# A change to a kernel

A Trainium2 kernel in Tile for eight cores. Each change is traced through the code before it is run; then its result is given, and at the end why.

## The inputs

From the reference program:

~~~python
kernel_name = 'mk_conv_seq_d2_conv_nchw512_2d7994'
~~~

The reference program's inputs, by name, type and shape, before any split over the cores:

~~~text
x: bfloat16 [8, 512, 32, 32]
L0_conv_gn_w: bfloat16 [512]
L0_conv_gn_b: bfloat16 [512]
L0_conv_qkv_w: bfloat16 [1536, 512]
L0_conv_out_w: bfloat16 [512, 512]
L0_conv_out_b: bfloat16 [512]
L1_conv_gn_scale: bfloat16 [512]
L1_conv_gn_bias: bfloat16 [512]
L1_conv_wq: bfloat16 [512, 512]
L1_conv_bq: bfloat16 [512]
L1_conv_wk: bfloat16 [512, 512]
L1_conv_bk: bfloat16 [512]
L1_conv_wv: bfloat16 [512, 512]
L1_conv_bv: bfloat16 [512]
L1_conv_wp: bfloat16 [512, 512]
L1_conv_bp: bfloat16 [512]
~~~

## The kernel

This version passes the check below.

~~~python
import concourse.bass as bass
import concourse.tile as tile
from concourse import mybir
from concourse.libnrt import PhysicalAddress, logical_to_physical_core_id, get_dma_mask_from_physical
BF = mybir.dt.bfloat16
F32 = mybir.dt.float32
I32 = mybir.dt.int32
ET = mybir.EngineType
ACT = mybir.ActivationFunctionType
OP = mybir.AluOpType
AX = mybir.AxisListType
C = 512
N = 1024
SCALE = float(C) ** -0.5
LO, HI = 1e-18, 1e18
def input_shard_spec():
    return {"x": (("core_a", "core_b", "hbm"), None, None, None)}
def kernel(tc, ins, outs):
    nc = tc.nc
    out = outs[0]
    ov = out.rearrange("b (t p) h w -> b p t (h w)", p=128)
    vcopy = nc.vector.tensor_copy
    acopy = nc.scalar.copy
    with tc.sbuf_pool(name="keep", bufs=1) as kp, tc.sbuf_pool(name="ptp", bufs=2) as ptp, \
            tc.sbuf_pool(name="small", bufs=3) as sm, \
            tc.psum_pool(name="psS", bufs=3) as psS, tc.psum_pool(name="psM", bufs=2) as psM, \
            tc.manual_schedule(engines={ET.PE}):
        l0_cm = tc.sbuf_pool(name="l0", bufs=1)
        lp0 = l0_cm.__enter__()
        def mm(dt=F32, n=512):
            return psM.tile([128, n], dt, tag="mm", name="mm")
        def st():
            return psS.tile([128, 2, 512], F32, tag="s", name="s")
        x = lp0.tile([128, 4, N], BF, name="x")
        xv = ins["x"][0].rearrange("(t p) h w -> p t (h w)", p=128)
        prg = lp0.tile([8, 128], BF, name="prg")
        prm = lp0.tile([24, 128], BF, name="prm")
        names = ["L0_conv_gn_w", "L0_conv_gn_b", "L0_conv_out_b", "L1_conv_gn_scale", "L1_conv_gn_bias",
                 "L1_conv_bq", "L1_conv_bv", "L1_conv_bp"]
        def load_row(dst, nm):
            nc.gpsimd.dma_start(out=dst, in_=ins[nm].rearrange("(t p) -> t p", p=128))
        for k in range(2):
            load_row(prg[4 * k:4 * k + 4, :], names[k])
        wqkv = lp0.tile([128, 3, 4, C], BF, name="wqkv")
        qv = ins["L0_conv_qkv_w"].rearrange("(p h t r) c -> t h r p c", p=4, h=2, t=3, r=64)
        nc.sync.dma_start(out=x[:, 0, :], in_=xv[:, 0, :])
        nc.scalar.dma_start(out=x[:, 3, :], in_=xv[:, 3, :])
        nc.sync.dma_start(out=x[:, 1, :], in_=xv[:, 1, :])
        nc.scalar.dma_start(out=x[:, 2, :], in_=xv[:, 2, :])
        ident = kp.tile([128, 128], BF, name="ident")
        ident_f = kp.tile([128, 128], F32, name="ident_f")
        gmat = kp.tile([128, 8, 16], F32, name="gmat")
        nc.gpsimd.memset(ident_f[:], 1.0)
        nc.gpsimd.affine_select(out=ident_f[:], in_=ident_f[:], compare_op=OP.is_equal, fill=0.0, base=0,
                                pattern=[[-1, 128]], channel_multiplier=1)
        nc.gpsimd.tensor_copy(ident[:], ident_f[:])
        gmat2 = kp.tile([128, 8, 16], F32, name="gmat2")
        nc.gpsimd.memset(gmat[:], 1.0 / 16.0)
        nc.gpsimd.affine_select(out=gmat[:], in_=gmat[:], compare_op=OP.is_ge, fill=0.0, base=0,
                                pattern=[[-16, 8], [0, 16]], channel_multiplier=1)
        nc.gpsimd.affine_select(out=gmat[:], in_=gmat[:], compare_op=OP.is_ge, fill=0.0, base=15,
                                pattern=[[16, 8], [0, 16]], channel_multiplier=-1)
        nc.gpsimd.tensor_scalar(gmat2[:], gmat[:], 0.5, None, OP.mult)
        gm = [g[:].rearrange("p a b -> p (a b)") for g in (gmat, gmat2)]
        for k in range(6):
            load_row(prm[4 * k:4 * k + 4, :], names[k + 2])
        for t in (1, 0, 2):
            for h in range(2):
                nc.sync.dma_start(out=wqkv[64 * h:64 * h + 64, t, :, :], in_=qv[t, h])
        wq1 = lp0.tile([128, 4, C], BF, name="wq1")
        wk1 = lp0.tile([128, 4, C], BF, name="wk1")
        wv1 = lp0.tile([128, 4, C], BF, name="wv1")
        for tl, nm in ((wq1, "L1_conv_wq"), (wk1, "L1_conv_wk"), (wv1, "L1_conv_wv")):
            nc.sync.dma_start(out=tl[:], in_=ins[nm].rearrange("(t p) c -> p t c", p=128))
        woT = lp0.tile([128, 4, C], BF, name="woT")
        wpT = lp0.tile([128, 4, C], BF, name="wpT")
        for tl, nm in ((woT, "L0_conv_out_w"), (wpT, "L1_conv_wp")):
            nc.sync.dma_start_transpose(out=tl[:], in_=ins[nm][:, :])
        mhalf = kp.tile([128, 4], F32, name="mhalf")
        nc.gpsimd.memset(mhalf[:], -0.5)
        ones = kp.tile([128, 128], F32, name="ones")
        nc.gpsimd.memset(ones[:], 1.0)
        one_b = kp.tile([128, 1], BF, name="one_b")
        nc.gpsimd.memset(one_b[:], 1.0)
        junk = kp.tile([128, N], BF, name="junk")
        def stats_dve(mv, t, src):
            n = src.free_size() // 512
            b6 = sm.tile([128, n, 6], F32, tag=f"b6{n}", name="b6", bufs=4)
            for k in range(n):
                nc.vector.bn_stats(b6[:, k, :], src[:, k * 512:k * 512 + 512])
            nc.vector.bn_aggr(mv[:, 0:2, t], b6[:])
        def stats_sq(mv, sl):
            m2 = sm.tile([128, 4], F32, tag="msq", name="msq")
            nc.vector.tensor_tensor(m2[:, sl], mv[:, 0, sl], mv[:, 0, sl], OP.mult)
            nc.vector.tensor_tensor(mv[:, 1, sl], mv[:, 1, sl], m2[:, sl], OP.add)
        def stats_act(mv, t, src, n):
            nc.scalar.activation(junk[:, 0:n], src, ACT.Identity, scale=1.0 / n, accum_out=mv[:, 0, t:t + 1])
            nc.scalar.activation(junk[:, 0:n], src, ACT.Square, scale=float(n) ** -0.5, accum_out=mv[:, 1, t:t + 1])
        def group_norm(mvs, eps, gw, gb, nm):
            gp = mm()
            for k, mv in enumerate(mvs):
                nc.tensor.matmul(gp[:, 0:8], lhsT=gm[len(mvs) - 1], rhs=mv[:].rearrange("p a b -> p (a b)"),
                                 start=k == 0, stop=k == len(mvs) - 1)
            m2 = sm.tile([128, 4], F32, name="m2" + nm, tag="m2")
            nc.scalar.activation(m2[:], gp[:, 0:4], ACT.Square)
            var = sm.tile([128, 4], F32, name="var" + nm, tag="var")
            nc.vector.scalar_tensor_tensor(var[:], gp[:, 4:8], eps, m2[:], OP.add, OP.subtract)
            mw = sm.tile([128, 4], F32, name="mw" + nm, tag="mw")
            nc.vector.tensor_tensor(mw[:], gp[:, 0:4], pv[:, gw:gw + 4], OP.mult)
            rs = sm.tile([128, 4], F32, name="rs" + nm, tag="rs")
            nc.vector.tensor_scalar(var[:], var[:], eps, None, OP.max)
            nc.gpsimd.tensor_tensor(rs[:], var[:], mhalf[:], OP.pow)
            a = kp.tile([128, 4], F32, name="a" + nm)
            nc.vector.tensor_tensor(mw[:], rs[:], mw[:], OP.mult)
            nc.vector.tensor_tensor(a[:], rs[:], pv[:, gw:gw + 4], OP.mult)
            b = kp.tile([128, 4], F32, name="b" + nm)
            nc.vector.tensor_tensor(b[:], pv[:, gb:gb + 4], mw[:], OP.subtract)
            return a, b
        def normalize(dst, src, a, b, sl):
            for t in range(4):
                if t != 3:
                    nc.vector.tensor_scalar(dst[:, t, sl], src[:, t, sl], a[:, t:t + 1], b[:, t:t + 1], OP.mult, OP.add)
                else:
                    nc.scalar.activation(dst[:, t, sl], src[:, t, sl], ACT.Identity, scale=a[:, t:t + 1], bias=b[:, t:t + 1])
        H = [slice(0, 512), slice(512, 1024)]
        mv0 = kp.tile([128, 2, 4], F32, name="mv0")
        stats_act(mv0, 3, x[:, 3, :], N)
        for t in (0, 1, 2):
            stats_dve(mv0, t, x[:, t, :])
        stats_sq(mv0, slice(0, 3))
        pv = kp.tile([128, 32], F32, name="pv")
        pvb = kp.tile([128, 32], BF, name="pvb")
        G0W, G0B, O0B, G1W, G1B, BQ, BV, BP = [4 * k for k in range(8)]
        h0 = lp0.tile([128, 4, N], BF, name="h0")
        def transpose_rows(dst, src, evac):
            tp = psM.tile([128, 4, 128], BF, tag="mm", name="tp")
            for ct in range(4):
                nc.tensor.transpose(tp[:, ct, :], src[:, ct * 128:ct * 128 + 128], ident[:])
            evac(dst, tp[:])
        wT = lp0.tile([128, 3, 4, C], BF, name="wT")
        def tr_qkv(t, p, evac):
            transpose_rows(wT[:, t, :, p * 128:p * 128 + 128], wqkv[:, t, p, :], evac)
        qT = lp0.tile([128, 4, N], BF, name="qT")
        kT = lp0.tile([128, 4, N], BF, name="kT")
        vA = lp0.tile([128, 8, 8, 65], BF, name="vA")
        nc.gpsimd.memset(vA[:, :, :, 64:65], 1.0)
        oN = lp0.tile([128, 8, C], BF, name="oN")
        oT = lp0.tile([128, 4, N], BF, name="oT")
        rinv0 = kp.tile([128, 8, 2, 4], F32, name="rinv0")
        def proj_qk(t, p, ih):
            dst = (qT, kT)[t]
            ps = mm()
            for ct in range(4):
                nc.tensor.matmul(ps[:], lhsT=wT[:, t, ct, p * 128:p * 128 + 128], rhs=h0[:, ct, H[ih]],
                                 start=ct == 0, stop=ct == 3)
            vcopy(dst[:, p, H[ih]], ps[:])
        def proj_v(jt):
            ps = mm()
            for ct in range(4):
                nc.tensor.matmul(ps[:], lhsT=h0[:, ct, jt * 128:jt * 128 + 128], rhs=wT[:, 2, ct, :],
                                 start=ct == 0, stop=ct == 3)
            vcopy(vA[:, jt, :, 0:64], ps[:].rearrange("p (h d) -> p h d", h=8))
        pts = {}
        def scores(p, ih, jts):
            if (p, ih) not in pts:
                pts[p, ih] = ptp.tile([128, 2, 8, 512], BF, tag="pt", name="pt")
            pt = pts[p, ih]
            ss = []
            for jt in jts:
                s = st()
                ss.append(s)
                for h in range(2):
                    nc.tensor.matmul(s[:, h, :], lhsT=kT[64 * h:64 * h + 64, p, jt * 128:jt * 128 + 128],
                                     rhs=qT[64 * h:64 * h + 64, p, H[ih]], start=True, stop=True)
            for s, jt in zip(ss, jts):
                nc.scalar.activation(pt[:, :, jt, :], s[:], ACT.Exp, scale=SCALE)
        def attend(p, ih, h):
            pt = pts[p, ih]
            hd = 2 * p + h
            ps = psM.tile([128, 4, 65], F32, tag="mm", name="av")
            for it in range(4):
                for jt in range(8):
                    nc.tensor.matmul(ps[:, it, :], lhsT=pt[:, h, jt, it * 128:it * 128 + 128],
                                     rhs=vA[:, jt, hd, :], start=jt == 0, stop=jt == 7)
            rv = rinv0[:, hd, ih, :]
            nc.vector.reciprocal(rv, ps[:, :, 64])
            nc.vector.tensor_tensor(oN[:, ih * 4:ih * 4 + 4, hd * 64:hd * 64 + 64], ps[:, :, 0:64],
                                    rv.unsqueeze(2).to_broadcast([128, 4, 64]), OP.mult)
        def otrans(p, ih):
            tp = psM.tile([128, 4, 128], BF, tag="mm", name="otp")
            for it in range(4):
                nc.tensor.transpose(tp[:, it, :], oN[:, ih * 4 + it, p * 128:p * 128 + 128], ident[:])
            vcopy(oT[:, p, H[ih]], tp[:].rearrange("p a b -> p (a b)"))
        A = kp.tile([128, 4, C], BF, name="A")
        BT = kp.tile([128, 4, C], BF, name="BT")
        def fold(dst, cts, l, r):
            ps = st()
            for u, ct in enumerate(cts):
                for o in range(4):
                    nc.tensor.matmul(ps[:, u, :], lhsT=l[:, o, ct * 128:ct * 128 + 128], rhs=r[:, o, :], start=o == 0, stop=o == 3)
            acopy(dst[:, cts[0]:cts[-1] + 1, :], ps[:, 0:len(cts), :])
        x1 = kp.tile([128, 4, N], BF, name="x1")
        mv1 = [kp.tile([128, 2, 4], F32, name=f"mv1_{k}") for k in range(2)]
        def out_proj(d, ih):
            ps = mm()
            for p in range(4):
                nc.tensor.matmul(ps[:], lhsT=woT[:, p, d * 128:d * 128 + 128], rhs=oT[:, p, H[ih]], start=p == 0, stop=p == 3)
            nc.vector.scalar_tensor_tensor(x1[:, d, H[ih]], ps[:], pv[:, O0B + d:O0B + d + 1], x[:, d, H[ih]], OP.add, OP.add)
            if d < 2 + ih:
                stats_act(mv1[ih], d, x1[:, d, H[ih]], 512)
            else:
                stats_dve(mv1[ih], d, x1[:, d, H[ih]])
            if d == 3:
                stats_sq(mv1[ih], slice(2 + ih, 4))
        def check_sums():
            r = rinv0[:].rearrange("p a b c -> p (a b c)")
            ge = sm.tile([128, 64], F32, name="ge", bufs=1)
            nc.vector.tensor_scalar(ge[:], r, LO, None, OP.is_ge)
            cnt = sm.tile([128, 1], F32, name="cnt", bufs=1)
            nc.vector.scalar_tensor_tensor(ge[:], r, HI, ge[:], OP.is_le, OP.mult, accum_out=cnt[:])
            ps = mm()
            nc.tensor.matmul(ps[0:1, 0:1], lhsT=cnt[:], rhs=ones[:, 0:1], start=True, stop=True)
            flag = sm.tile([1, 1], I32, name="flag", bufs=1)
            nc.vector.tensor_scalar(flag[:], ps[0:1, 0:1], 8191.5, None, OP.is_lt)
            return flag
        def safe_attention():
            with tc.For_i(0, N, 128) as i0:
                qs = sm.tile([128, 4, 128], BF, name="qs", bufs=1)
                vcopy(qs[:], qT[:, :, bass.ds(i0, 128)])
                on = sm.tile([128, C], BF, name="on", bufs=1)
                for hd in range(8):
                    p, h = hd // 2, slice(64 * (hd % 2), 64 * (hd % 2) + 64)
                    s = st()
                    for u in range(2):
                        nc.tensor.matmul(s[:, u, :], lhsT=qs[h, p, :], rhs=kT[h, p, H[u]], start=True, stop=True)
                    sf = s[:].rearrange("p a b -> p (a b)")
                    nm = sm.tile([128, 1], F32, tag="nm", name="nm")
                    nc.vector.reduce_max(out=nm[:], in_=sf, axis=AX.X, negate=True)
                    nc.vector.tensor_scalar(nm[:], nm[:], SCALE, None, OP.mult)
                    e = sm.tile([128, N], BF, tag="pr", name="e", bufs=4)
                    nc.scalar.activation(e[:], sf, ACT.Exp, bias=nm[:], scale=SCALE)
                    tp = psM.tile([128, 8, 128], BF, tag="mm", name="etp")
                    for jt in range(8):
                        nc.tensor.transpose(tp[:, jt, :], e[:, jt * 128:jt * 128 + 128], ident[:])
                    eT = sm.tile([128, 8, 128], BF, tag="pr", name="eT", bufs=4)
                    vcopy(eT[:], tp[:])
                    o = mm()
                    for jt in range(8):
                        nc.tensor.matmul(o[:, 0:65], lhsT=eT[:, jt, :], rhs=vA[:, jt, hd, :], start=jt == 0, stop=jt == 7)
                    rv = sm.tile([128, 1], F32, tag="rv", name="rv")
                    nc.vector.reciprocal(rv[:], o[:, 64:65])
                    nc.vector.tensor_scalar(on[:, hd * 64:hd * 64 + 64], o[:, 0:64], rv[:], None, OP.mult)
                tp = psM.tile([128, 4, 128], BF, tag="mm", name="otp")
                for p in range(4):
                    nc.tensor.transpose(tp[:, p, :], on[:, p * 128:p * 128 + 128], ident[:])
                vcopy(oT[:, :, bass.ds(i0, 128)], tp[:])
        bias1 = kp.tile([128, 8], F32, name="bias1")
        def fold_bias():
            ps = mm()
            vcopy(pvb[:], pv[:])
            for ct in range(4):
                for o in range(4):
                    nc.tensor.matmul(ps[:, ct:ct + 1], lhsT=wk1[:, o, ct * 128:ct * 128 + 128],
                                     rhs=pvb[:, BQ + o:BQ + o + 1], start=o == 0, stop=o == 3)
            for ct in range(4):
                for o in range(4):
                    nc.tensor.matmul(ps[:, 4 + ct:5 + ct], lhsT=wpT[:, o, ct * 128:ct * 128 + 128],
                                     rhs=pvb[:, BV + o:BV + o + 1], start=o == 0, stop=o == 3)
            vcopy(bias1[:], ps[:, 0:8])
            nc.vector.tensor_tensor(bias1[:, 4:8], bias1[:, 4:8], pv[:, BP:BP + 4], OP.add)
        def load_params(src, lo, n):
            pps = st()
            prm_f = pps[:].rearrange("p a b -> p (a b)").bitcast(BF)
            nc.tensor.transpose(prm_f[:, 0:n], src[:], ident[0:n, 0:n])
            vcopy(pv[:, lo:lo + n], prm_f[:, 0:n])
        load_params(prg, 0, 8)
        tr_qkv(1, 0, acopy)
        a0, b0 = group_norm([mv0], 1e-5, G0W, G0B, "0")
        tr_qkv(0, 0, acopy)
        tr_qkv(1, 1, acopy)
        tr_qkv(0, 1, acopy)
        for ih in range(2):
            normalize(h0, x, a0, b0, H[ih])
        proj_qk(1, 0, 0)
        proj_qk(0, 0, 0)
        proj_qk(1, 0, 1)
        def U(f, *a):
            return lambda: f(*a)
        fill = {
            (0, 0): [U(tr_qkv, 2, 0, vcopy), U(tr_qkv, 2, 1, vcopy), U(tr_qkv, 2, 2, vcopy), U(tr_qkv, 2, 3, vcopy),
                     U(proj_qk, 0, 0, 1), U(load_params, prm, 8, 24)] + [U(proj_v, j) for j in range(8)],
            (0, 1): [U(proj_qk, 1, 1, 0), U(proj_qk, 1, 1, 1), U(proj_qk, 0, 1, 0), U(proj_qk, 0, 1, 1),
                     U(attend, 0, 0, 0), U(attend, 0, 0, 1)],
            (1, 0): [U(tr_qkv, 1, 2, vcopy), U(tr_qkv, 0, 2, vcopy), U(tr_qkv, 1, 3, vcopy), U(tr_qkv, 0, 3, vcopy),
                     U(otrans, 0, 0), U(attend, 0, 1, 0), U(attend, 0, 1, 1)],
            (1, 1): [U(proj_qk, 1, 2, 0), U(proj_qk, 1, 2, 1), U(proj_qk, 0, 2, 0), U(proj_qk, 0, 2, 1),
                     U(otrans, 0, 1), U(attend, 1, 0, 0), U(attend, 1, 0, 1)],
            (2, 0): [U(otrans, 1, 0), U(attend, 1, 1, 0), U(attend, 1, 1, 1)],
            (2, 1): [U(proj_qk, 1, 3, 0), U(proj_qk, 1, 3, 1), U(proj_qk, 0, 3, 0), U(proj_qk, 0, 3, 1),
                     U(otrans, 1, 1), U(attend, 2, 0, 0), U(attend, 2, 0, 1)],
            (3, 0): [U(otrans, 2, 0), U(attend, 2, 1, 0), U(attend, 2, 1, 1)],
            (3, 1): [U(attend, 3, 0, 0), U(attend, 3, 0, 1), U(otrans, 2, 1), U(fold_bias), U(otrans, 3, 0)],
        }
        for p in range(4):
            for ih in range(2):
                q = fill[p, ih]
                done = 0
                for k in range(4):
                    scores(p, ih, (2 * k, 2 * k + 1))
                    upto = (len(q) * (k + 1) + 3) // 4
                    for f in q[done:upto]:
                        f()
                    done = upto
        fold(A, (0, 1), wq1, wk1)
        attend(3, 1, 0)
        attend(3, 1, 1)
        fold(A, (2,), wq1, wk1)
        flag = check_sums()
        otrans(3, 1)
        unsafe = nc.values_load(flag[:], engines=(ET.PE, ET.DVE, ET.Activation, ET.Pool, ET.SP), min_val=0, max_val=1)
        with tc.If(unsafe > 0):
            safe_attention()
        for ih in range(2):
            for d in range(4):
                out_proj(d, ih)
        fold(A, (3,), wq1, wk1)
        a1, b1 = group_norm(mv1, 1e-6, G1W, G1B, "1")
        h1 = kp.tile([128, 4, N], BF, name="h1")
        for ih in range(2):
            normalize(h1, x1, a1, b1, H[ih])
        fold(BT, (0, 1), wv1, wpT)
        fold(BT, (2, 3), wv1, wpT)
        l0_cm.__exit__(None, None, None)
        l1_cm = tc.sbuf_pool(name="l1", bufs=1, reuse_waits="tile")
        lp1 = l1_cm.__enter__()
        x1b = lp1.tile([128, 4, N], BF, name="x1b")
        for t in range(4):
            nc.gpsimd.tensor_scalar(x1b[:, t, :], x1[:, t, :], 1.0, bias1[:, 4 + t:5 + t], OP.mult, OP.add)
        q1 = lp1.tile([128, 4, N], BF, name="q1")
        v1 = lp1.tile([128, 8, C], BF, name="v1")
        y = lp1.tile([128, 4 * N], BF, name="y")
        p1 = ptp.tile([128, 8, N], BF, tag="pt", name="p1")
        land = lp1.tile([128, 7, 4 * N], BF, name="land")
        pr = {}
        def l1_q(ih, ct):
            ps = mm()
            for c in range(4):
                nc.tensor.matmul(ps[:], lhsT=A[:, c, ct * 128:ct * 128 + 128], rhs=h1[:, c, H[ih]], start=c == 0, stop=c == 3)
            nc.vector.tensor_scalar(q1[:, ct, H[ih]], ps[:], bias1[:, ct:ct + 1], SCALE, OP.add, OP.mult)
        def l1_s(it):
            s = st()
            for c in range(4):
                for u in range(2):
                    nc.tensor.matmul(s[:, u, :], lhsT=q1[:, c, it * 128:it * 128 + 128], rhs=h1[:, c, H[u]],
                                     start=c == 0, stop=c == 3)
            sf = s[:].rearrange("p a b -> p (a b)")
            nm = sm.tile([128, 1], F32, tag="nm", name="nm")
            nc.vector.reduce_max(out=nm[:], in_=sf, axis=AX.X, negate=True)
            pr[it] = sm.tile([128, N], BF, tag="pr", name="pr", bufs=4)
            l = sm.tile([128, 1], F32, tag="l", name="l")
            nc.scalar.activation(pr[it][:], sf, ACT.Exp, bias=nm[:], scale=1.0, accum_out=l[:])
            rv = sm.tile([128, 1], F32, tag="rv", name="rv")
            nc.vector.reciprocal(rv[:], l[:])
            nc.vector.tensor_scalar(pr[it][:], pr[it][:], rv[:], None, OP.mult)
        def l1_t(it):
            tp = psM.tile([128, 8, 128], BF, tag="mm", name="ptr")
            for jt in range(8):
                nc.tensor.transpose(tp[:, jt, :], pr[it][:, jt * 128:jt * 128 + 128], ident[:])
            (acopy if it in (4, 6) else vcopy)(p1[:, :, it * 128:it * 128 + 128], tp[:])
        def l1_v(jt):
            ps = mm()
            for c in range(4):
                nc.tensor.matmul(ps[:], lhsT=h1[:, c, jt * 128:jt * 128 + 128], rhs=BT[:, c, :], start=c == 0, stop=c == 3)
            (vcopy if jt % 2 else acopy)(v1[:, jt, :], ps[:])
        pieces = []
        def l1_out(ct, k, lo, n):
            ps = psM.tile([128, k, n], F32, tag="mm", name="o")
            for u in range(k):
                for jt in range(8):
                    nc.tensor.matmul(ps[:, u, :], lhsT=v1[:, jt, (ct + u) * 128:(ct + u) * 128 + 128],
                                     rhs=p1[:, jt, lo:lo + n], start=jt == 0, stop=jt == 7)
            sl = slice(lo, lo + n)
            at = slice(lo * 4 + ct * n, lo * 4 + (ct + k) * n)
            nc.vector.tensor_tensor(y[:, at].rearrange("p (c n) -> p c n", c=k), ps[:], x1b[:, ct:ct + k, sl], OP.add)
            pieces.append((range(ct, ct + k), sl, at))
        for ct in range(4):
            l1_q(0, ct)
        for f in (U(l1_s, 0), U(l1_v, 0), U(l1_s, 1), U(l1_v, 1), U(l1_s, 2), U(l1_v, 2), U(l1_t, 0), U(l1_s, 3),
                  U(l1_v, 3), U(l1_t, 1), U(l1_q, 1, 0), U(l1_v, 4), U(l1_t, 2), U(l1_q, 1, 1), U(l1_v, 5),
                  U(l1_q, 1, 2), U(l1_v, 6), U(l1_t, 3), U(l1_q, 1, 3), U(l1_v, 7),
                  U(l1_out, 0, 1, 0, 512), U(l1_out, 1, 1, 0, 512), U(l1_s, 4), U(l1_s, 5), U(l1_out, 2, 1, 0, 512),
                  U(l1_s, 6), U(l1_t, 4), U(l1_s, 7), U(l1_t, 5), U(l1_out, 0, 2, 512, 256), U(l1_t, 6),
                  U(l1_out, 2, 2, 512, 256), U(l1_out, 3, 1, 0, 512), U(l1_t, 7), U(l1_out, 0, 2, 768, 256),
                  U(l1_out, 2, 1, 768, 256), U(l1_out, 3, 1, 768, 256)):
            f()
        with tc.collective(replica_groups=[list(range(8))], shared_outs=[land[:]], sems=len(pieces)) as cc:
            for arm in tc.SwitchCoreId([ET.Pool, ET.SP], n=128):
                rank = arm.logical % 8
                root = logical_to_physical_core_id(arm.logical - rank, arm.node_id_4)
                rpa = PhysicalAddress.from_phys(root, node_id=arm.node_id_4)
                if rank == 0:
                    cc.wait_entry_barrier(synchronizes=[land[:]])
                    n = sum(bin(get_dma_mask_from_physical(
                        logical_to_physical_core_id(arm.logical + r, arm.node_id_4), root)).count("1") for r in range(1, 8))
                    for s, (cts, sl, at) in enumerate(pieces):
                        nc.sync.dma_start(out=ov[0, :, cts.start:cts.stop, sl],
                                          in_=y[:, at].rearrange("p (c n) -> p c n", c=len(cts)))
                        cc.wait_inc(cc.sems[s], n, acquire=[land[:, :, at]])
                        w = (at.stop - at.start) // len(cts)
                        for u, c in enumerate(cts):
                            nc.sync.dma_start(out=ov[1:8, :, c, sl].rearrange("b p n -> p b n"),
                                              in_=land[:, :, at.start + u * w:at.start + u * w + w])
                else:
                    mask = get_dma_mask_from_physical(arm.pa.phys, root)
                    for s, (cts, sl, at) in enumerate(pieces):
                        cc.remote_dma(land[:, rank - 1, at], y[:, at], remote_sem=cc.sems[s],
                                      pid=rpa.pnc, routing_id=rpa.rid, dma_engine_mask=mask)
        l1_cm.__exit__(None, None, None)
~~~

## The check

Each version is built for the chip and then run in the instruction-level simulator with its race detector on. The run must end, and the outputs must be finite and agree with the reference within bounds. A version can fail by a data race, a semaphore race, a deadlock, NaN or inf, wrong values, a read of memory that it has not written, or a refusal by the build. The simulator fills memory that was never written with NaN and refuses most reads of bytes that still belong to an earlier tile. Tile gives a tile its slot at its first write; tiles of one tag take their slots in the order in which the code first writes them, while other ready work may be reordered; a deadlock over slots is found when the kernel is built.

## Change 1, to the kernel above

~~~diff
--- before.py
+++ after.py
@@ -41,9 +41,10 @@
             nc.gpsimd.dma_start(out=dst, in_=ins[nm].rearrange("(t p) -> t p", p=128))
         for k in range(2):
             load_row(prg[4 * k:4 * k + 4, :], names[k])
-        wqkv = lp0.tile([128, 3, 4, C], BF, name="wqkv")
-        qv = ins["L0_conv_qkv_w"].rearrange("(p h t r) c -> t h r p c", p=4, h=2, t=3, r=64)
-        nc.sync.dma_start(out=x[:, 0, :], in_=xv[:, 0, :])
+        wT = lp0.tile([128, 4, 3 * C], BF, name="wT")
+        wTv = wT[:].rearrange("c t (h k r) -> c t k h r", h=8, k=3)
+        for k in range(2):
+            nc.sync.dma_start(out=x[:, 0, k * 512:k * 512 + 512], in_=xv[:, 0, k * 512:k * 512 + 512])
         nc.scalar.dma_start(out=x[:, 3, :], in_=xv[:, 3, :])
         nc.sync.dma_start(out=x[:, 1, :], in_=xv[:, 1, :])
         nc.scalar.dma_start(out=x[:, 2, :], in_=xv[:, 2, :])
@@ -64,9 +65,9 @@
         gm = [g[:].rearrange("p a b -> p (a b)") for g in (gmat, gmat2)]
         for k in range(6):
             load_row(prm[4 * k:4 * k + 4, :], names[k + 2])
-        for t in (1, 0, 2):
-            for h in range(2):
-                nc.sync.dma_start(out=wqkv[64 * h:64 * h + 64, t, :, :], in_=qv[t, h])
+        for p in range(4):
+            nc.sync.dma_start_transpose(out=wT[:, :, p * 384:p * 384 + 384],
+                                        in_=ins["L0_conv_qkv_w"][p * 384:p * 384 + 384, :])
         wq1 = lp0.tile([128, 4, C], BF, name="wq1")
         wk1 = lp0.tile([128, 4, C], BF, name="wk1")
         wv1 = lp0.tile([128, 4, C], BF, name="wv1")
@@ -89,10 +90,8 @@
             for k in range(n):
                 nc.vector.bn_stats(b6[:, k, :], src[:, k * 512:k * 512 + 512])
             nc.vector.bn_aggr(mv[:, 0:2, t], b6[:])
-        def stats_sq(mv, sl):
-            m2 = sm.tile([128, 4], F32, tag="msq", name="msq")
-            nc.vector.tensor_tensor(m2[:, sl], mv[:, 0, sl], mv[:, 0, sl], OP.mult)
-            nc.vector.tensor_tensor(mv[:, 1, sl], mv[:, 1, sl], m2[:, sl], OP.add)
+            nc.vector.scalar_tensor_tensor(mv[:, 1, t:t + 1], mv[:, 0, t:t + 1], mv[:, 0, t:t + 1], mv[:, 1, t:t + 1],
+                                           OP.mult, OP.add)
         def stats_act(mv, t, src, n):
             nc.scalar.activation(junk[:, 0:n], src, ACT.Identity, scale=1.0 / n, accum_out=mv[:, 0, t:t + 1])
             nc.scalar.activation(junk[:, 0:n], src, ACT.Square, scale=float(n) ** -0.5, accum_out=mv[:, 1, t:t + 1])
@@ -127,39 +126,30 @@
         stats_act(mv0, 3, x[:, 3, :], N)
         for t in (0, 1, 2):
             stats_dve(mv0, t, x[:, t, :])
-        stats_sq(mv0, slice(0, 3))
         pv = kp.tile([128, 32], F32, name="pv")
         pvb = kp.tile([128, 32], BF, name="pvb")
         G0W, G0B, O0B, G1W, G1B, BQ, BV, BP = [4 * k for k in range(8)]
         h0 = lp0.tile([128, 4, N], BF, name="h0")
-        def transpose_rows(dst, src, evac):
-            tp = psM.tile([128, 4, 128], BF, tag="mm", name="tp")
-            for ct in range(4):
-                nc.tensor.transpose(tp[:, ct, :], src[:, ct * 128:ct * 128 + 128], ident[:])
-            evac(dst, tp[:])
-        wT = lp0.tile([128, 3, 4, C], BF, name="wT")
-        def tr_qkv(t, p, evac):
-            transpose_rows(wT[:, t, :, p * 128:p * 128 + 128], wqkv[:, t, p, :], evac)
         qT = lp0.tile([128, 4, N], BF, name="qT")
         kT = lp0.tile([128, 4, N], BF, name="kT")
         vA = lp0.tile([128, 8, 8, 65], BF, name="vA")
         nc.gpsimd.memset(vA[:, :, :, 64:65], 1.0)
-        oN = lp0.tile([128, 8, C], BF, name="oN")
+        oN = lp0.tile([128, 4, 8, 128], BF, name="oN")
         oT = lp0.tile([128, 4, N], BF, name="oT")
         rinv0 = kp.tile([128, 8, 2, 4], F32, name="rinv0")
         def proj_qk(t, p, ih):
             dst = (qT, kT)[t]
             ps = mm()
             for ct in range(4):
-                nc.tensor.matmul(ps[:], lhsT=wT[:, t, ct, p * 128:p * 128 + 128], rhs=h0[:, ct, H[ih]],
+                nc.tensor.matmul(ps[:], lhsT=wTv[:, ct, t, 2 * p:2 * p + 2, :], rhs=h0[:, ct, H[ih]],
                                  start=ct == 0, stop=ct == 3)
             vcopy(dst[:, p, H[ih]], ps[:])
-        def proj_v(jt):
-            ps = mm()
+        def proj_v(jt, g):
+            ps = mm(n=256)
             for ct in range(4):
-                nc.tensor.matmul(ps[:], lhsT=h0[:, ct, jt * 128:jt * 128 + 128], rhs=wT[:, 2, ct, :],
+                nc.tensor.matmul(ps[:], lhsT=h0[:, ct, jt * 128:jt * 128 + 128], rhs=wTv[:, ct, 2, 4 * g:4 * g + 4, :],
                                  start=ct == 0, stop=ct == 3)
-            vcopy(vA[:, jt, :, 0:64], ps[:].rearrange("p (h d) -> p h d", h=8))
+            vcopy(vA[:, jt, 4 * g:4 * g + 4, 0:64], ps[:].rearrange("p (h d) -> p h d", h=4))
         pts = {}
         def scores(p, ih, jts):
             if (p, ih) not in pts:
@@ -184,12 +174,15 @@
                                      rhs=vA[:, jt, hd, :], start=jt == 0, stop=jt == 7)
             rv = rinv0[:, hd, ih, :]
             nc.vector.reciprocal(rv, ps[:, :, 64])
-            nc.vector.tensor_tensor(oN[:, ih * 4:ih * 4 + 4, hd * 64:hd * 64 + 64], ps[:, :, 0:64],
+            nc.vector.tensor_tensor(oN[:, p, ih * 4:ih * 4 + 4, h * 64:h * 64 + 64], ps[:, :, 0:64],
                                     rv.unsqueeze(2).to_broadcast([128, 4, 64]), OP.mult)
         def otrans(p, ih):
+            nc.sync.dma_start_transpose(out=oT[:, p, H[ih]].rearrange("c (t i) -> c t i", t=4),
+                                        in_=oN[:, p, ih * 4:ih * 4 + 4, :].rearrange("i t c -> i (t c)"))
+        def otrans_pe(p, ih):
             tp = psM.tile([128, 4, 128], BF, tag="mm", name="otp")
             for it in range(4):
-                nc.tensor.transpose(tp[:, it, :], oN[:, ih * 4 + it, p * 128:p * 128 + 128], ident[:])
+                nc.tensor.transpose(tp[:, it, :], oN[:, p, ih * 4 + it, :], ident[:])
             vcopy(oT[:, p, H[ih]], tp[:].rearrange("p a b -> p (a b)"))
         A = kp.tile([128, 4, C], BF, name="A")
         BT = kp.tile([128, 4, C], BF, name="BT")
@@ -199,6 +192,11 @@
                 for o in range(4):
                     nc.tensor.matmul(ps[:, u, :], lhsT=l[:, o, ct * 128:ct * 128 + 128], rhs=r[:, o, :], start=o == 0, stop=o == 3)
             acopy(dst[:, cts[0]:cts[-1] + 1, :], ps[:, 0:len(cts), :])
+        def fold_mm(dst, ct, l, r):
+            ps = mm()
+            for o in range(4):
+                nc.tensor.matmul(ps[:], lhsT=l[:, o, ct * 128:ct * 128 + 128], rhs=r[:, o, :], start=o == 0, stop=o == 3)
+            vcopy(dst[:, ct, :], ps[:])
         x1 = kp.tile([128, 4, N], BF, name="x1")
         mv1 = [kp.tile([128, 2, 4], F32, name=f"mv1_{k}") for k in range(2)]
         def out_proj(d, ih):
@@ -206,12 +204,10 @@
             for p in range(4):
                 nc.tensor.matmul(ps[:], lhsT=woT[:, p, d * 128:d * 128 + 128], rhs=oT[:, p, H[ih]], start=p == 0, stop=p == 3)
             nc.vector.scalar_tensor_tensor(x1[:, d, H[ih]], ps[:], pv[:, O0B + d:O0B + d + 1], x[:, d, H[ih]], OP.add, OP.add)
-            if d < 2 + ih:
+            if d < 3 - ih:
                 stats_act(mv1[ih], d, x1[:, d, H[ih]], 512)
             else:
                 stats_dve(mv1[ih], d, x1[:, d, H[ih]])
-            if d == 3:
-                stats_sq(mv1[ih], slice(2 + ih, 4))
         def check_sums():
             r = rinv0[:].rearrange("p a b c -> p (a b c)")
             ge = sm.tile([128, 64], F32, name="ge", bufs=1)
@@ -273,62 +269,67 @@
             prm_f = pps[:].rearrange("p a b -> p (a b)").bitcast(BF)
             nc.tensor.transpose(prm_f[:, 0:n], src[:], ident[0:n, 0:n])
             vcopy(pv[:, lo:lo + n], prm_f[:, 0:n])
+        warm = kp.tile([128, 512], BF, name="warm")
+        nc.vector.memset(warm[:], 1.0)
+        def warm_up(n):
+            w = st()
+            for _ in range(n):
+                nc.tensor.matmul(w[:, 0, :], lhsT=warm[:, 0:128], rhs=warm[:], start=True, stop=True)
         load_params(prg, 0, 8)
-        tr_qkv(1, 0, acopy)
+        warm_up(8)
         a0, b0 = group_norm([mv0], 1e-5, G0W, G0B, "0")
-        tr_qkv(0, 0, acopy)
-        tr_qkv(1, 1, acopy)
-        tr_qkv(0, 1, acopy)
         for ih in range(2):
             normalize(h0, x, a0, b0, H[ih])
+        warm_up(8)
         proj_qk(1, 0, 0)
         proj_qk(0, 0, 0)
         proj_qk(1, 0, 1)
         def U(f, *a):
             return lambda: f(*a)
+        def PK(t, p, ih):
+            return 1.05, lambda: proj_qk(t, p, ih)
+        def PV(jts, g):
+            return [(0.53, U(proj_v, jt, g)) for jt in jts]
+        def AT(p, ih):
+            return [(1.1, U(attend, p, ih, h)) for h in range(2)] + [(0.0, U(otrans, p, ih))]
         fill = {
-            (0, 0): [U(tr_qkv, 2, 0, vcopy), U(tr_qkv, 2, 1, vcopy), U(tr_qkv, 2, 2, vcopy), U(tr_qkv, 2, 3, vcopy),
-                     U(proj_qk, 0, 0, 1), U(load_params, prm, 8, 24)] + [U(proj_v, j) for j in range(8)],
-            (0, 1): [U(proj_qk, 1, 1, 0), U(proj_qk, 1, 1, 1), U(proj_qk, 0, 1, 0), U(proj_qk, 0, 1, 1),
-                     U(attend, 0, 0, 0), U(attend, 0, 0, 1)],
-            (1, 0): [U(tr_qkv, 1, 2, vcopy), U(tr_qkv, 0, 2, vcopy), U(tr_qkv, 1, 3, vcopy), U(tr_qkv, 0, 3, vcopy),
-                     U(otrans, 0, 0), U(attend, 0, 1, 0), U(attend, 0, 1, 1)],
-            (1, 1): [U(proj_qk, 1, 2, 0), U(proj_qk, 1, 2, 1), U(proj_qk, 0, 2, 0), U(proj_qk, 0, 2, 1),
-                     U(otrans, 0, 1), U(attend, 1, 0, 0), U(attend, 1, 0, 1)],
-            (2, 0): [U(otrans, 1, 0), U(attend, 1, 1, 0), U(attend, 1, 1, 1)],
-            (2, 1): [U(proj_qk, 1, 3, 0), U(proj_qk, 1, 3, 1), U(proj_qk, 0, 3, 0), U(proj_qk, 0, 3, 1),
-                     U(otrans, 1, 1), U(attend, 2, 0, 0), U(attend, 2, 0, 1)],
-            (3, 0): [U(otrans, 2, 0), U(attend, 2, 1, 0), U(attend, 2, 1, 1)],
-            (3, 1): [U(attend, 3, 0, 0), U(attend, 3, 0, 1), U(otrans, 2, 1), U(fold_bias), U(otrans, 3, 0)],
+            (0, 0): [PK(0, 0, 1), (0.1, U(load_params, prm, 8, 24))] + PV(range(8), 0),
+            (0, 1): [PK(1, 1, 0), PK(1, 1, 1), PK(0, 1, 0)] + AT(0, 0),
+            (1, 0): PV(range(0, 3), 1) + AT(0, 1) + [PK(0, 1, 1)],
+            (1, 1): [PK(1, 2, 0), PK(1, 2, 1), PK(0, 2, 0)] + AT(1, 0),
+            (2, 0): PV(range(3, 8), 1) + AT(1, 1) + [PK(0, 2, 1)],
+            (2, 1): [PK(1, 3, 0), PK(1, 3, 1), PK(0, 3, 0)] + AT(2, 0),
+            (3, 0): [PK(0, 3, 1)] + AT(2, 1) + [(0.8, fold_bias)],
+            (3, 1): [(1.05, U(fold_mm, A, 0, wq1, wk1))] + AT(3, 0),
         }
         for p in range(4):
             for ih in range(2):
-                q = fill[p, ih]
-                done = 0
+                total = sum(c for c, _ in fill[p, ih])
+                q = list(fill[p, ih])
+                done = 0.0
                 for k in range(4):
                     scores(p, ih, (2 * k, 2 * k + 1))
-                    upto = (len(q) * (k + 1) + 3) // 4
-                    for f in q[done:upto]:
+                    while q and (k == 3 or done + q[0][0] / 2 <= total * (k + 1) / 4):
+                        c, f = q.pop(0)
+                        done += c
                         f()
-                    done = upto
-        fold(A, (0, 1), wq1, wk1)
+        fold(A, (1, 2), wq1, wk1)
         attend(3, 1, 0)
         attend(3, 1, 1)
-        fold(A, (2,), wq1, wk1)
+        fold(A, (3,), wq1, wk1)
         flag = check_sums()
-        otrans(3, 1)
+        otrans_pe(3, 1)
         unsafe = nc.values_load(flag[:], engines=(ET.PE, ET.DVE, ET.Activation, ET.Pool, ET.SP), min_val=0, max_val=1)
         with tc.If(unsafe > 0):
             safe_attention()
         for ih in range(2):
             for d in range(4):
                 out_proj(d, ih)
-        fold(A, (3,), wq1, wk1)
+        fold(BT, (0, 1), wv1, wpT)
         a1, b1 = group_norm(mv1, 1e-6, G1W, G1B, "1")
         h1 = kp.tile([128, 4, N], BF, name="h1")
         for ih in range(2):
             normalize(h1, x1, a1, b1, H[ih])
-        fold(BT, (0, 1), wv1, wpT)
         fold(BT, (2, 3), wv1, wpT)
         l0_cm.__exit__(None, None, None)
         l1_cm = tc.sbuf_pool(name="l1", bufs=1, reuse_waits="tile")
@@ -368,10 +369,12 @@
                 nc.tensor.transpose(tp[:, jt, :], pr[it][:, jt * 128:jt * 128 + 128], ident[:])
             (acopy if it in (4, 6) else vcopy)(p1[:, :, it * 128:it * 128 + 128], tp[:])
         def l1_v(jt):
-            ps = mm()
-            for c in range(4):
-                nc.tensor.matmul(ps[:], lhsT=h1[:, c, jt * 128:jt * 128 + 128], rhs=BT[:, c, :], start=c == 0, stop=c == 3)
-            (vcopy if jt % 2 else acopy)(v1[:, jt, :], ps[:])
+            ps = st()
+            for u in range(2):
+                for c in range(4):
+                    nc.tensor.matmul(ps[:, u, :], lhsT=h1[:, c, (jt + u) * 128:(jt + u) * 128 + 128], rhs=BT[:, c, :],
+                                     start=c == 0, stop=c == 3)
+            acopy(v1[:, jt:jt + 2, :], ps[:])
         pieces = []
         def l1_out(ct, k, lo, n):
             ps = psM.tile([128, k, n], F32, tag="mm", name="o")
@@ -385,13 +388,12 @@
             pieces.append((range(ct, ct + k), sl, at))
         for ct in range(4):
             l1_q(0, ct)
-        for f in (U(l1_s, 0), U(l1_v, 0), U(l1_s, 1), U(l1_v, 1), U(l1_s, 2), U(l1_v, 2), U(l1_t, 0), U(l1_s, 3),
-                  U(l1_v, 3), U(l1_t, 1), U(l1_q, 1, 0), U(l1_v, 4), U(l1_t, 2), U(l1_q, 1, 1), U(l1_v, 5),
-                  U(l1_q, 1, 2), U(l1_v, 6), U(l1_t, 3), U(l1_q, 1, 3), U(l1_v, 7),
-                  U(l1_out, 0, 1, 0, 512), U(l1_out, 1, 1, 0, 512), U(l1_s, 4), U(l1_s, 5), U(l1_out, 2, 1, 0, 512),
-                  U(l1_s, 6), U(l1_t, 4), U(l1_s, 7), U(l1_t, 5), U(l1_out, 0, 2, 512, 256), U(l1_t, 6),
-                  U(l1_out, 2, 2, 512, 256), U(l1_out, 3, 1, 0, 512), U(l1_t, 7), U(l1_out, 0, 2, 768, 256),
-                  U(l1_out, 2, 1, 768, 256), U(l1_out, 3, 1, 768, 256)):
+        for f in (U(l1_s, 0), U(l1_v, 0), U(l1_s, 1), U(l1_v, 2), U(l1_t, 0), U(l1_s, 2), U(l1_v, 4), U(l1_t, 1),
+                  U(l1_s, 3), U(l1_v, 6), U(l1_t, 2), U(l1_q, 1, 0), U(l1_q, 1, 1), U(l1_q, 1, 2), U(l1_t, 3),
+                  U(l1_q, 1, 3), U(l1_out, 0, 1, 0, 512), U(l1_out, 1, 1, 0, 512), U(l1_s, 4), U(l1_s, 5),
+                  U(l1_out, 2, 1, 0, 512), U(l1_out, 3, 1, 0, 512), U(l1_t, 4), U(l1_s, 6), U(l1_t, 5), U(l1_s, 7),
+                  U(l1_out, 0, 2, 512, 256), U(l1_t, 6), U(l1_out, 2, 2, 512, 256), U(l1_t, 7),
+                  U(l1_out, 0, 2, 768, 256), U(l1_out, 2, 1, 768, 256), U(l1_out, 3, 1, 768, 256)):
             f()
         with tc.collective(replica_groups=[list(range(8))], shared_outs=[land[:]], sems=len(pieces)) as cc:
             for arm in tc.SwitchCoreId([ET.Pool, ET.SP], n=128):
~~~

### Trace

1. Hunks in order.
- x[:, 0] arrives in two DMAs; `wqkv`/`qv` go; `wT` becomes [128, 4, 1536] with view `wTv`.
- Six strided loads become four `dma_start_transpose` on sync.
- `stats_sq` goes; its work moves into `stats_dve`.
- PE weight transposes go; `oN` becomes [128, 4, 8, 128].
- `proj_qk`/`proj_v` read `wTv`; `proj_v` is split by `g`.
- `otrans` becomes a DMA transpose; `otrans_pe` and `fold_mm` are new.
- The `out_proj` statistics split, `warm`/`warm_up`, the fill lists with costs, and the fold order change.
- `l1_v` takes two row tiles in an "s" tile; the tail list is reordered.

2. Do the weight columns land where `wTv` looks? The old view `(p h t r)` with h=2, t=3, r=64 puts row index at head*192 + t*64 + r. The new view `c t (h k r) -> c t k h r`, h=8, k=3, has r=64 and the same index. The transpose for p writes columns p*384 to p*384+383, heads 2p and 2p+1. The kept `woT` load gives out[c, t, r] = in[r, t*128+c]; the new one has [384, 512] in and [128, 4, 384] out, the same form. 384 is a multiple of 16, and 768 p bytes is 32-byte aligned. p=0 gives 0..383, p=3 gives 1152..1535: all 1536 are written.

3. Operands of the projections. `wTv[:, ct, t, 2 * p:2 * p + 2, :]` is [128, 2, 64], step 192 between heads: 128 stationary columns, partitions from dim 0. Output row h*64+r of pair p matches the old `wT` order. In `proj_v`, `wTv[:, ct, 2, 4 * g:4 * g + 4, :]` is [128, 4, 64], 256 columns into `mm(n=256)`, 1 KiB in one bank. The evacuation goes to `vA[:, jt, 4g:4g+4, 0:64]` with h=4, matching 256 = 4*64. The operand is 3-D while `ps[:]` is 2-D; element counts agree, and the Trainium skill describes operands as start address plus step/count pairs, so the hardware form is legal. Whether the builder compares ranks is not printed; this stays a residual risk.

4. Statistics. `scalar_tensor_tensor(mv[:, 1, t], mv[:, 0, t], mv[:, 0, t], mv[:, 1, t], mult, add)` is mean*mean + var, the E[x²] that `stats_sq` made. The scalar is an fp32 [128, 1]. mv0 columns 0..2 come from DVE and 3 from ACT. For mv1[0], d=0..2 go to ACT and 3 to DVE; for mv1[1], 0..1 to ACT and 2..3 to DVE. Every column is written once in its final form, and no call of `stats_sq` remains.

5. `otrans`: `oN[:, p, ih*4:ih*4+4, :]` is contiguous per partition, 4*128, so it merges to [128, 512]. Out [128, 4, 128] gets out[c, t, i] = in[i, t*128+c], which is head-pair channel c at position ih*512 + t*128 + i, as the PE path stored. `attend` writes `oN[:, p, ih*4:..., h*64:...]`, [128, 4, 64], shapes equal to `ps[:, :, 0:64]`. Both heads precede their `otrans` in `AT`. The destination is SBUF, 2-byte, issued from sync: legal by the Trainium skill's DMA page. Could two transposing streams corrupt each other? Every transpose is on sync, one stream. Tile tracks the tiles for the PE read in `out_proj`, so the queue order need not be relied on.

6. Fill lists: does a producer come late? The inner loop empties `q` at k == 3, so each list ends within its phase. scores(0,1) needs q(0,0,1): in (0,0). scores(1,0) needs k(1) both halves and q(1) half 0: in (0,1). scores(1,1) needs PK(0,1,1): in (1,0). Pair 2: (1,1) and (2,0). Pair 3: (2,1) and PK(0,3,1) in (3,0). V group 0 is complete in (0,0), before attend(0,0) in (0,1). Group 1: tiles 0..2 in (1,0), 3..7 in (2,0), before attend(2,0) in (2,1). `load_params(prm)` runs in (0,0), before `fold_bias` in (3,0) and `out_proj`.

7. "pt" has two slots. scores(1,0) reuses the slot of (0,0), whose attends ended in (0,1). (3,1) reuses that of (2,1), attended in (3,0). p1 reuses that of (3,0), attended in (3,1). No PE-order cycle.

8. PSUM: "s" is 3*2 banks, "mm" 2*1, total 8 as before. `warm_up` writes `w[:, 0, :]` and reads nothing from it; `warm` is memset whole by DVE. `fold_mm` uses one bank. `l1_v` writes both banks of an "s" tile and `acopy` takes [128, 2, 512] to `v1[:, jt:jt+2, :]`. Its matmuls need only h1 and BT, so its slot is freed independently of later PE work.

9. Folds: A[0] by `fold_mm`, A[1..2], A[3]; BT[0..1] then BT[2..3] before `l0_cm.__exit__`. All four columns are written before `l1_q`/`l1_v`.

10. Tail: `l1_v` at 0, 2, 4, 6 fills v1[0..7] before the first `l1_out`. t0..t3 precede the 512-wide pieces, q(1, *) precede `l1_s` 4, t4/t5 precede 512..767, t6/t7 precede 768. "pr" with 4 slots: at most two are live (s4, s5; then s6 after t4). Pieces: 4 + 2 + 3 = 9, covering each (ct, column) once; the sums for `sems` and arms follow `len(pieces)`.

11. Space: lp0 loses 12,288 bytes of `wqkv`, keeps `wT` at 12,288 and `oN` at 8,192; kp gains 1,024. The remote DMAs come long after the last transpose, whose result feeds `out_proj`, and Tile serializes transposes against remote sends.

12. Weighing: layouts, order, slots and statistics all close. The riskiest new access is the SBUF-to-SBUF transpose into `oT`, closed by its `rearrange("c (t i) -> c t i", t=4)`; the strided 3-D matmul operand is next. The forecast is a pass, with a build refusal as the main alternative.

Verdict before the run: it passes the check (chance of passing: 82 in 100).

### Result

The version was refused by the build.

~~~text
AssertionError: matmul: the stationary operand (lhsT) lowers to [[6144, 128], [192, 2], [1, 64]], which must be a [K, M] pattern with exactly one free dimension (got 3 dims including the partition dim); slice or rearrange lhsT so its free dims merge (the compiler back end: "RHS AP can only have one free dimension")
~~~

## Trying a fix

The message refuses a stationary operand [[6144, 128], [192, 2], [1, 64]]: 128 partitions of 6144 elements, then two free dims. It comes from lhsT=wTv[:, ct, t, 2 * p:2 * p + 2, :] in proj_qk. The change keeps the weight rows in the order head, k, r, so heads 2p and 2p+1 of one projection lie 3 * 64 = 192 columns apart and their 64-column runs cannot merge. Step 3 judged only the hardware form. A repair can put the 128 columns of a pair side by side while keeping the DMA transposes. Doing so at the transposing load, 64 rows per head and projection, also gives proj_v a plain 2-D moving operand. Splitting the matmul by head would cure proj_qk alone and double its instructions.

~~~diff
--- before.py
+++ after.py
@@ -42,6 +42,5 @@
         for k in range(2):
             load_row(prg[4 * k:4 * k + 4, :], names[k])
-        wT = lp0.tile([128, 4, 3 * C], BF, name="wT")
-        wTv = wT[:].rearrange("c t (h k r) -> c t k h r", h=8, k=3)
+        wT = lp0.tile([128, 3, 4, C], BF, name="wT")
         for k in range(2):
             nc.sync.dma_start(out=x[:, 0, k * 512:k * 512 + 512], in_=xv[:, 0, k * 512:k * 512 + 512])
@@ -66,7 +65,9 @@
         for k in range(6):
             load_row(prm[4 * k:4 * k + 4, :], names[k + 2])
-        for p in range(4):
-            nc.sync.dma_start_transpose(out=wT[:, :, p * 384:p * 384 + 384],
-                                        in_=ins["L0_conv_qkv_w"][p * 384:p * 384 + 384, :])
+        for hd in range(8):
+            for t in (1, 0, 2):
+                r0 = hd * 192 + t * 64
+                nc.sync.dma_start_transpose(out=wT[:, t, :, hd * 64:hd * 64 + 64],
+                                            in_=ins["L0_conv_qkv_w"][r0:r0 + 64, :])
         wq1 = lp0.tile([128, 4, C], BF, name="wq1")
         wk1 = lp0.tile([128, 4, C], BF, name="wk1")
@@ -142,5 +143,5 @@
             ps = mm()
             for ct in range(4):
-                nc.tensor.matmul(ps[:], lhsT=wTv[:, ct, t, 2 * p:2 * p + 2, :], rhs=h0[:, ct, H[ih]],
+                nc.tensor.matmul(ps[:], lhsT=wT[:, t, ct, p * 128:p * 128 + 128], rhs=h0[:, ct, H[ih]],
                                  start=ct == 0, stop=ct == 3)
             vcopy(dst[:, p, H[ih]], ps[:])
@@ -148,5 +149,5 @@
             ps = mm(n=256)
             for ct in range(4):
-                nc.tensor.matmul(ps[:], lhsT=h0[:, ct, jt * 128:jt * 128 + 128], rhs=wTv[:, ct, 2, 4 * g:4 * g + 4, :],
+                nc.tensor.matmul(ps[:], lhsT=h0[:, ct, jt * 128:jt * 128 + 128], rhs=wT[:, 2, ct, g * 256:g * 256 + 256],
                                  start=ct == 0, stop=ct == 3)
             vcopy(vA[:, jt, 4 * g:4 * g + 4, 0:64], ps[:].rearrange("p (h d) -> p h d", h=4))
~~~

Each stationary operand is now 128 adjacent columns and each moving one in `proj_v` 256. The 24 transposes of [64, 512] into [128, 4, 64] cover 3 * 8 * 64 = 1536 columns; 64 is a multiple of 16, every start is 128-byte aligned, and wT keeps its 12,288 bytes. The new risk is a limit on the smaller transpose. The SBUF-to-SBUF transpose in otrans is traced only after the refused line and may hide a second fault. A pass is the likelier outcome. Chance of passing: 77 in 100.

The patched version passed the check.

The pass confirms that both projections build and compute right values with `wT` as [128, 3, 4, C], and that `otrans` hid no second fault; the patched version was not run on a chip. The patch cures the fault and gives up only the four large loads for 24 smaller ones. "Step 3 judged only the hardware form" is too strong: it also matched element counts and left a rank comparison as "a residual risk".

## Why change 1 failed

The deciding rule is in the build's message: a stationary operand (outside the DoubleRow modes, as here) must be a [K, M] pattern with exactly one free dimension. Before the change, `wT` held each projection's heads side by side, so `wT[:, t, ct, p * 128:p * 128 + 128]` was one run. `proj_v` used `wTv` only as the moving operand, `rhs`; "RHS" in the message stands in its quotation of the compiler back end, as the ground for refusing `lhsT`.

On a chip. The build refuses this version, so no program exists and nothing reaches a chip.

The trace in hindsight. Step 3 went wrong. It found the exact operand, "[128, 2, 64], step 192 between heads: 128 stationary columns", and took the general description of operands as start address plus step/count pairs for proof that the hardware form is legal. That description is of engine operands in general, while the build holds the stationary operand of a matmul, outside the DoubleRow modes, to one free dimension once its free dims have merged. The step weighed element counts and a possible rank comparison, and never asked whether the stationary side takes more than one free dimension.

The old code pointed the other way: each `lhsT` it printed was one contiguous slice or a merged view, as in `gm`, whose `rearrange("p a b -> p (a b)")` flattens `gmat`. Step 12 ranked this operand second, behind the SBUF-to-SBUF transpose in `otrans` that the patched version keeps and passes with. It also says that "layouts, order, slots and statistics all close"; the layout of `wT` did not close, since `proj_qk` could not take its weights from it as a stationary operand.

To carry over. When a weight layout changes so that `lhsT` becomes a strided view, work out its step/count pairs: outside the DoubleRow modes the free dimensions must merge into one, a condition this build's message puts on the stationary operand.
